# A change to a kernel

A Trainium2 kernel in raw Bass. Each change is traced through the code before it is run; then its result is given, and at the end why.

## The inputs

The reference program's inputs, by name, type and shape:

~~~text
x: float32 [3125, 256]
src: int32 [50000]
dst: int32 [50000]
L0_gnn_W: float32 [256, 256]
L0_gnn_b: float32 [256]
L1_gnn_Wq: float32 [256, 256]
L1_gnn_bq: float32 [256]
L1_gnn_Wk: float32 [256, 256]
L1_gnn_bk: float32 [256]
L1_gnn_Wv: float32 [256, 256]
L1_gnn_bv: float32 [256]
L1_gnn_Wskip: float32 [256, 256]
L1_gnn_bskip: float32 [256]
L1_gnn_Wgate: float32 [1, 768]
L1_gnn_bgate: float32 [1]
L1_gnn_ln_w: float32 [256]
L1_gnn_ln_b: float32 [256]
L1_gnn_prelu_a: float32 []
L2_gnn_weight: float32 [256, 256]
L2_gnn_attn_l: float32 [4, 64]
L2_gnn_attn_r: float32 [4, 64]
L3_gnn_W1: float32 [256, 256]
L3_gnn_b1: float32 [256]
L3_gnn_W2: float32 [256, 256]
L3_gnn_b2: float32 [256]
~~~

## The kernel

This version passes the check below. Parts that the changes do not touch are left out, as marked.

~~~python
from contextlib import ExitStack
import concourse.bass as bass
from concourse import mybir
F32 = mybir.dt.float32
BF16 = mybir.dt.bfloat16
I32 = mybir.dt.int32
ALU = mybir.AluOpType
ACT = mybir.ActivationFunctionType
X_AXIS = mybir.AxisListType.X
P = 128
N = 3125
E = 50000
D = 256
H = 4
HD = D // H
NT = 26
USED = -(-N // P)
TAIL = N - (USED - 1) * P
ROWS = 392
FULL_ROWS = E // P
PAD_ROW = ROWS - 1
PAD_DST = 1 << 20
NW = 416
WG = 104
GRP = 8
RING = 2 * GRP
ITER = NW // RING
AW = D + 2 * H
BIG = 1.0e30
EPS = 1e-5
NPAIR = NT // 2
TABLES = 4
SW = D + 1
def gnn_kernel(nc, x, edges, edges_t, w_all, w_l2, bias, attn, wgate, scalars, out):
    ctx = ExitStack()
    with ctx:
        def sb(name, shape, dt=F32):
            return ctx.enter_context(nc.sbuf_tensor(name, shape, dt))
        def sem(name):
            return ctx.enter_context(nc.semaphore(name))
        def table(name, width):
            return nc.dram_tensor(name, [NT * P, width], F32).ap()
        y0_table = table("y0_table", D)
        q_table = table("q_table", D)
        v_table = table("v_table", D)
        l2_table = table("l2_table", AW)
        al_table = table("al_table", H)
        sums = [nc.dram_tensor(f"sums{n}", [NT * P + P, SW], F32).ap() for n in range(TABLES)]
        edge_rows = nc.dram_tensor("edge_rows", [ROWS, 2 * P], I32).ap()
        src_rows = nc.dram_tensor("src_rows", [NW, P], F32).ap()
        feat = sb("feat", [P, NT, D])
        acc = [sb(f"acc{n}", [P, NT, AW]) for n in range(2)]
        aux = sb("aux", [P, NT, D])
        ring = sb("ring", [P, RING, D + H])
        mask = sb("mask", [P, 2, GRP, P])
        maskT = sb("maskT", [P, GRP, P])
        pairs = sb("pairs", [P, 2 * GRP * P])
        w_sb = sb("w_sb", [P, 2, 7 * D])
        w2_sb = sb("w2_sb", [P, 2, AW])
        bias_bc = sb("bias_bc", [P, 9 * D])
        wgate_bc = sb("wgate_bc", [P, 3 * D])
        scal_bc = sb("scal_bc", [P, 2])
        stage = sb("stage", [P, 2, D])
        xT = sb("xT", [P, 2, 2, P])
        ident = sb("ident", [P, P])
        ones = sb("ones", [P, P])
# ... lines 67 to 91 left out
        dsq = sb("dsq", [P, NT])
        dinv = sb("dinv", [P, NT])
# ... lines 94 to 101 left out
        mv = sb("mv", [P, NT, 2])
        sd = sb("sd", [P, NT])
        rstd = sb("rstd", [P, NT])
        small = sb("small", [P, 4, NT])
        ral = sb("ral", [P, NT, H])
        alpha = sb("alpha", [P, NT, H])
        den4 = sb("den4", [P, NT, H])
        eps_col = sb("eps_col", [P, 1])
# ... lines 110 to 113 left out
        spare_row = sb("spare_row", [P, 1])
        def within(tensor, at, shape, dt=F32):
            words = 1
            for n in shape[1:]:
                words *= n
            flat = tensor[:] if len(tensor.shape) == 2 else tensor[:].rearrange("p t f -> p (t f)")
            flat = flat[0:shape[0], at:at + words]
            flat = flat if dt == F32 else flat.bitcast(dt)
            names = "xyz"[:len(shape) - 1]
            sizes = dict(zip(names, shape[1:]))
            sizes.pop(names[0])
            return flat.rearrange(f"p ({' '.join(names)}) -> p {' '.join(names)}", **sizes) if len(names) > 1 else flat
        NB = NW // 32
# ... lines 127 to 178 left out
        ps = ctx.enter_context(nc.psum_tensor("ps", [P, 8, 512], F32))
        ps_flat = ps[:].rearrange("p b c -> p (b c)")
        in_edges, in_x, in_w = sem("in_edges"), sem("in_x"), sem("in_w")
        rows_got, l2_got, out_stored = sem("rows_got"), sem("l2_got"), sem("out_stored")
        y0_stored, qv_stored, l2_stored, rows_stored = (sem("y0_stored"), sem("qv_stored"),
                                                      sem("l2_stored"), sem("rows_stored"))
        zeros_ready, cleared = sem("zeros_ready"), sem("cleared")
        row_in = [sem(f"row_in{n}") for n in range(2)]
        summed_in = [sem(f"summed_in{n}") for n in range(TABLES)]
# ... lines 188 to 193 left out
        var_ready, rooted, feat_ready = sem("var_ready"), sem("rooted"), sem("feat_ready")
        logit_ready, gate_ready = sem("logit_ready"), sem("gate_ready")
        l2_logits, l2_exps = sem("l2_logits"), sem("l2_exps")
        y0_ready, qv_ready, ks_ready = sem("y0_ready"), sem("qv_ready"), sem("ks_ready")
        l2_ready, y3_ready, out_ready = sem("l2_ready"), sem("y3_ready"), sem("out_ready")
        dinv_ready = sem("dinv_ready")
        runs_cleared, in_runs, falls_ready = sem("runs_cleared"), sem("in_runs"), sem("falls_ready")
# ... lines 201 to 212 left out
        staged = sem("staged")
        turned = sem("turned")
        xT_ready = sem("xT_ready")
        projected = sem("projected")
        evacuated = sem("evacuated")
        block_turned, block_out = sem("block_turned"), sem("block_out")
        AGG0, SCORE, ATT, SPREAD = range(4)
        mask_ready = [sem(f"mask_ready{n}") for n in range(4)]
        summed = {n: sem(f"summed{n}") for n in (AGG0, ATT)}
        added = {n: sem(f"added{n}") for n in (AGG0, ATT)}
        maskT_full = {n: sem(f"maskT_full{n}") for n in (SCORE, SPREAD)}
        maskT_ready = {n: sem(f"maskT_ready{n}") for n in (SCORE, SPREAD)}
        prod_ready = sem("prod_ready")
        k_ready, scored = sem("k_ready"), sem("scored")
        ev_ready = sem("ev_ready")
        same_made, idx_steps = sem("same_made"), sem("idx_steps")
        same_ready, dup_full, idx_ready = sem("same_ready"), sem("dup_full"), sem("idx_ready")
        row_full, row_out, group_in = sem("row_full"), sem("row_out"), sem("group_in")
        chunk_used, tri_ready, srcf_ready = sem("chunk_used"), sem("tri_ready"), sem("srcf_ready")
        XW, QV, K, SKIP, L2P, L3P = range(6)
        NGRP = NW // GRP
        GATHERS = [AGG0, SCORE, ATT]
        HALF = NT // 2
        def part(n):
            return acc[n // 2][:, (n % 2) * HALF:(n % 2 + 1) * HALF, :]
        block = ctx.enter_context(nc.Block())
        @block.sync
        def _(sp):
# ... lines 241 to 257 left out
            def store(table_ap, src, done):
                sp.dma_start(table_ap.rearrange("(t p) f -> p t f", p=P), src).then_inc(done, 16)
# ... lines 260 to 267 left out
                def load_row(row):
                    sp.dma_start(row_i, edges[row, :].rearrange("r e -> (r e)").partition_broadcast(P)
                                 ).then_inc(row_loaded, 16)
# ... lines 271 to 275 left out
            sp.wait_ge(rowsf_ready, 1)
            sp.dma_start(src_rows.rearrange("(g p) e -> p g e", p=WG), rows_f[:, :, 0:P]).then_inc(rows_stored, 16)
            sp.wait_ge(y0_ready, HALF + 1)
            store(y0_table, aux[:], y0_stored)
            sp.wait_ge(qv_ready, 1)
            store(q_table, acc[0][:, :, 0:D], qv_stored)
            store(v_table, acc[1][:, :, 0:D], qv_stored)
            sp.wait_ge(l2_ready, 1)
            store(l2_table, acc[0][:], l2_stored)
            with nc.allow_non_contiguous_dma(reason="16 bytes of each node, once"):
                store(al_table, acc[0][:, :, D + H:AW], l2_stored)
            def load_sources(start_row, half):
                sp.dma_start(src_row[:, half, :, :].rearrange("p w e -> p (w e)"),
                             src_rows[start_row, :].rearrange("w e -> (w e)").partition_broadcast(P)
                             ).then_inc(row_in[half], 16)
            sp.wait_ge(srcf_ready, 1)
            sp.wait_ge(rows_stored, 16)
            load_sources(slice(0, GRP), 0)
            load_sources(slice(GRP, 2 * GRP), 1)
# ... lines 295 to 318 left out
        def _(pool):
# ... lines 320 to 346 left out
                def put_edges(n):
                    pool.sem_inc(pool_steps, 1)
                    pool.indirect_dma_start(out=edge_rows.rearrange("r (e s) -> (r e) s", s=2), in_=pair_i[0:n, :],
                                            out_offset=bass.IndirectOffsetOnAxis(ap=rank_i[0:n, :], axis=0),
                                            in_offset=None).then_inc(edge_put, 16)
# ... lines 352 to 363 left out
            def gathers(loop, table_ap, free, per_group, later):
                before = GATHERS.index(loop) * NGRP
                with pool.Fori(0, ITER) as i:
                    for half in range(2):
                        pool.wait_ge(free, i * (2 * per_group) + (half * per_group + later))
                        pool.sem_inc(pool_steps, 1)
                        pool.tensor_copy(idx_stage[:, half, :],
                                         srcT[:, bass.ds(i * RING + half * GRP, GRP)]).then_inc(idx_staged, 1)
                        pool.wait_ge(idx_staged, i * 2 + (before + half + 1))
                        pool.sem_inc(pool_steps, 1)
                        for j in range(GRP):
                            slot = half * GRP + j
                            pool.indirect_dma_start(
                                out=ring[:, slot, 0:D], out_offset=None, in_=table_ap,
                                in_offset=bass.IndirectOffsetOnAxis(ap=idx_stage[:, half, j:j + 1], axis=0),
                            ).then_inc(got[slot], 16)
            pool.wait_ge(y0_stored, 16)
            gathers(AGG0, y0_table, summed[AGG0], GRP, GRP)
            pool.wait_ge(qv_stored, 32)
            gathers(SCORE, q_table, scored, 4, 0)
            pool.wait_ge(scored, 4 + NW // 2)
            gathers(ATT, v_table, summed[ATT], GRP, GRP)
            pool.wait_ge(l2_stored, 32)
            for t in range(USED):
                pool.indirect_dma_start(out=acc[1][:, t, :], out_offset=None, in_=l2_table,
# ... lines 389 to 415 left out
        def _(act):
            act.wait_ge(const_ready, 9)
            def turn_nodes(proj, features):
                base = proj * NT
                act.wait_ge(feat_ready, features)
                with act.Fori(0, NPAIR) as i:
                    for a in range(2):
                        nc.scalar.copy(stage[:, a, :], feat[:, bass.ds(i * 2 + a, 1), :]
                                       .rearrange("p a b -> p (a b)")).then_inc(staged, 1)
                    for a in range(2):
                        act.wait_ge(turned, i * 2 + (base + a + 1))
                        act.wait_ge(projected, i * 2 + (base + a + 1))
                        nc.scalar.copy(xT[:, a, :, :].rearrange("p k n -> p (k n)"),
                                       ps[:, a, 0:2 * P]).then_inc(xT_ready, 1)
            def blocks_out(first, dst):
                for g in range(NB):
                    act.wait_ge(block_turned, first + g + 1)
                    src = ps[:, (first + g) % 2, 0:P]
                    if len(dst(g).shape) == 3:
                        src = src.rearrange("p (w h) -> p w h", h=H)
                    nc.scalar.copy(dst(g), src).then_inc(block_out, 1)
            def root(n):
                act.wait_ge(var_ready, n)
                nc.scalar.activation(sd[:], mv[:, :, 1], ACT.Sqrt, bias=eps_col[:, 0:1]).then_inc(rooted, 1)
            act.sem_inc(evacuated, 2)
            act.wait_ge(in_x, 32)
            with act.Fori(0, NPAIR) as i:
# ... lines 443 to 445 left out
                for a in range(2):
                    act.wait_ge(turned, i * 2 + (a + 1))
                    act.wait_ge(projected, i * 2 + (a + 1))
                    nc.scalar.copy(xT[:, a, :, :].rearrange("p k n -> p (k n)"),
                                   ps[:, a, 0:2 * P]).then_inc(xT_ready, 1)
                for a in range(2):
                    act.wait_ge(projected, i * 2 + (a + 3))
                    nc.scalar.copy(aux[:, bass.ds(i * 2 + a, 1), :].rearrange("p a b -> p (a b)"),
                                   ps[:, 2 + a, 0:D]).then_inc(evacuated, 1)
            act.wait_ge(deg_ready, 1)
            nc.scalar.activation(dsq[:], deg[:], ACT.Sqrt, bias=ones[:, 0:1]).then_inc(deg_rooted, 1)
            act.wait_ge(dinv_ready, 1)
            act.wait_ge(evacuated, 2 + NT)
            for t in range(HALF, NT):
                nc.scalar.mul(aux[:, t, :], aux[:, t, :], dinv[:, t:t + 1]).then_inc(y0_ready, 1)
            blocks_out(0, lambda g: turnedT[:, g, :])
            root(1)
            turn_nodes(QV, 1)
            turn_nodes(K, 1)
            act.sem_inc(maskT_ready[SCORE], 2)
            with act.Fori(0, NGRP) as g:
                for half in range(2):
                    act.wait_ge(maskT_full[SCORE], g * 2 + (half + 1))
                    act.wait_ge(k_ready, g * 4 + 4)
                    nc.scalar.copy(maskT[:, half * 4:half * 4 + 4, :].rearrange("p a b -> p (a b)"),
                                   ps[:, half, :]).then_inc(maskT_ready[SCORE], 1)
            blocks_out(NB, lambda g: turnedT[:, g, :])
            act.wait_ge(less_m, 1)
            nc.scalar.activation(turnedT, turnedT, ACT.Exp, scale=HD ** -0.5).then_inc(exps_ready, 1)
            blocks_out(2 * NB, lambda g: score[:, g * 32:g * 32 + 32, :])
            with act.Fori(0, NT) as t:
                nc.scalar.copy(stage[:, 0, :], feat[:, bass.ds(t, 1), :]
                               .rearrange("p a b -> p (a b)")).then_inc(staged, 1)
                act.wait_ge(turned, t + (SKIP * NT + 1))
                nc.scalar.copy(xT[:, 0, :, :].rearrange("p k n -> p (k n)"),
                               ps[:, 0, 0:2 * P]).then_inc(xT_ready, 1)
                act.wait_ge(projected, t + (SKIP * NT + 3))
                nc.scalar.copy(aux[:, bass.ds(t, 1), :].rearrange("p a b -> p (a b)"),
                               ps[:, 1, 0:D]).then_inc(evacuated, 1)
            act.wait_ge(logit_ready, 1)
            nc.scalar.activation(small[:, 2, :], small[:, 0, :], ACT.Sigmoid,
                                 bias=scal_bc[:, 1:2]).then_inc(gate_ready, 1)
            root(2)
            root(3)
            turn_nodes(L2P, 2)
            act.wait_ge(l2_logits, 1)
            nc.scalar.activation(alpha[:], ral[:], ACT.Exp).then_inc(l2_exps, 1)
            root(4)
            turn_nodes(L3P, 3)
            act.sem_inc(maskT_ready[SPREAD], 2)
            act.sem_inc(row_out, 4)
            with act.Fori(0, ITER) as i:
                for side in range(2):
                    for half in range(2):
                        act.wait_ge(maskT_full[SPREAD], i * 4 + (side * 2 + half + 1))
                        act.wait_ge(row_full, i * RING + side * GRP)
                        nc.scalar.copy(maskT[:, half * 4:half * 4 + 4, :].rearrange("p a b -> p (a b)"),
                                       ps[:, half, :]).then_inc(maskT_ready[SPREAD], 1)
                    act.wait_ge(group_in, i * 2 + side)
                    for j in range(GRP):
                        act.wait_ge(row_full, i * RING + (side * GRP + j + 1))
                        nc.scalar.copy(ring[:, side * GRP + j, 0:SW], ps[:, 2 + j % 4, 0:SW]).then_inc(row_out, 1)
            root(5)
            root(6)
        @block.tensor
        def _(pe):
            pe.wait_ge(const_ready, 9)
            pe.wait_ge(ones_ready, 1)
            pe.sem_inc(projected, 2)
            def project(proj, w, c0, n):
                base = proj * NT
                with pe.Fori(0, NPAIR) as i:
                    for a in range(2):
                        pe.wait_ge(staged, i * 2 + (base + a + 1))
                        pe.transpose(ps[:, a, 0:P], stage[:, a, 0:P], ident[:])
                        pe.transpose(ps[:, a, P:2 * P], stage[:, a, P:2 * P], ident[:]).then_inc(turned, 1)
                    for a in range(2):
                        pe.wait_ge(xT_ready, i * 2 + (base + a + 1))
                        pe.wait_ge(evacuated, i * 2 + (base + a + 1))
                        pe.matmul(ps[:, 2 + a, 0:n], xT[:, a, 0, :], w[:, 0, c0:c0 + n], start=True, stop=False)
                        pe.matmul(ps[:, 2 + a, 0:n], xT[:, a, 1, :], w[:, 1, c0:c0 + n],
                                  start=False, stop=True).then_inc(projected, 1)
            def turn_blocks(first, src):
                for g in range(NB):
                    if first + g >= 2:
                        pe.wait_ge(block_out, first + g - 1)
                    pe.transpose(ps[:, (first + g) % 2, 0:P], src(g), ident[:]).then_inc(block_turned, 1)
            def spread_ends(n):
                pe.wait_ge(ends_ready, n)
                for side in range(2):
                    mm = pe.matmul(ps[:, 2 + side, 0:NW], same_head[:],
                                   ends[:, side, :, :].rearrange("p b n -> p (b n)"), start=True, stop=True)
                mm.then_inc(ends_spread, 1)
            def aggregate(loop, banks, width, beside=None):
                before = GATHERS.index(loop) * ITER * 16
                pe.sem_inc(summed[loop], RING)
                with pe.Fori(0, ITER) as i:
                    for half in range(2):
                        pe.wait_ge(mask_ready[loop], i * 2 + (half + 1))
                        for j in range(GRP):
                            slot = half * GRP + j
                            if loop == ATT:
                                pe.wait_ge(ev_ready, i * GRP + (half * 4 + j // 2 + 1))
                            else:
                                pe.wait_ge(got[slot], i * 16 + (before + 16))
                            pe.wait_ge(added[loop], i * RING + (slot + 1))
                            pe.matmul(ps[:, 8 - banks + j % banks, 0:width], mask[:, half, j, :],
                                      ring[:, slot, 0:width],
                                      start=True, stop=True).then_inc(summed[loop], 1)
                            if beside and j % 2 == 1:
                                beside(i, half * 4 + j // 2)
            def turn_masks(loop, i, half):
                pe.wait_ge(mask_ready[loop], i * 2 + (half + 1))
                pe.wait_ge(maskT_ready[loop], i * 4 + (2 * half + 2))
                for j in range(GRP):
                    tr = pe.transpose(ps[:, j // 4, (j % 4) * P:(j % 4 + 1) * P], mask[:, half, j, :], ident[:])
                    if j % 4 == 3:
                        tr.then_inc(maskT_full[loop], 1)
                pe.wait_ge(maskT_ready[loop], i * 4 + (2 * half + 4))
            pe.matmul(ps[:, 7, 0:NT], zero_b, zero_b[:, 0:NT], start=True, stop=False, skip_group_check=True)
            def count(i, group):
                pe.wait_ge(place_ready, i * 4 + (group + 1))
                for j in range(GRP):
                    mm = pe.matmul(ps[:, 7, 0:NT], at_place[:, group, j, :],
                                   in_tile[:, bass.ds(i * (4 * GRP) + group * GRP + j, 1), :]
                                   .rearrange("p a b -> p (a b)"),
                                   start=False, stop=False, skip_group_check=True)
                mm.then_inc(counted, 1)
# ... lines 574 to 603 left out
                def look_up(n):
                    pe.matmul(ps[0:n, 4, 0:NT], place_hotT[:, 0:n], next_rank, start=True, stop=True)
                    pe.matmul(ps[:, 5, 0:NT], place_hot[0:n, :], tile_hot[0:n, :], start=True,
                              stop=True).then_inc(looked_up, 1)
# ... lines 608 to 621 left out
            tr.then_inc(rowsT_ready, 1)
            pe.wait_ge(evacuated, 2 + NT)
            pe.wait_ge(keys_ready, 1)
            turn_blocks(0, lambda g: key4[:, g * 32:g * 32 + 32, :].rearrange("p a b -> p (a b)"))
            spread_ends(1)
            pe.wait_ge(y0_stored, 16)
            pe.wait_ge(starts_ready, 1)
            aggregate(AGG0, 8, D)
            pe.wait_ge(added[AGG0], 8 + NW)
            project(QV, w_sb, D, 2 * D)
            project(K, w_sb, 3 * D, D)
            pe.wait_ge(ks_ready, 1)
            pe.sem_inc(k_ready, 4)
            tile_regs = [pe.alloc_register(f"k_tile{j}") for j in range(GRP)]
            with pe.Fori(0, ITER) as i:
                for half in range(2):
# ... lines 638 to 640 left out
                    for j in range(GRP):
# ... lines 642 to 645 left out
                                       start=True, stop=True)
                        if j % 2 == 1:
                            mm.then_inc(k_ready, 1)
            pe.wait_ge(scored, 4 + NW // 2)
            turn_blocks(NB, lambda g: score[:, g * 32:g * 32 + 32, :].rearrange("p a b -> p (a b)"))
            spread_ends(2)
            pe.wait_ge(block_out, 2 * NB)
            pe.wait_ge(exps_ready, 1)
            turn_blocks(2 * NB, lambda g: turnedT[:, g, :])
            def skip(t, step):
                if step == 0:
                    pe.wait_ge(staged, t + (SKIP * NT + 1))
                    pe.wait_ge(xT_ready, t + SKIP * NT)
                    pe.transpose(ps[:, 0, 0:P], stage[:, 0, 0:P], ident[:])
                    pe.transpose(ps[:, 0, P:2 * P], stage[:, 0, P:2 * P], ident[:]).then_inc(turned, 1)
                elif step == 4:
                    pe.wait_ge(xT_ready, t + (SKIP * NT + 1))
                    pe.wait_ge(evacuated, t + (SKIP * NT + 2))
                    pe.matmul(ps[:, 1, 0:D], xT[:, 0, 0, :], w_sb[:, 0, 4 * D:5 * D], start=True, stop=False)
                    pe.matmul(ps[:, 1, 0:D], xT[:, 0, 1, :], w_sb[:, 1, 4 * D:5 * D], start=False, stop=False)
                    pe.matmul(ps[:, 1, 0:D], ones[0:1, :], bias_bc[0:1, 4 * D:5 * D], start=False,
                              stop=True).then_inc(projected, 1)
            aggregate(ATT, 4, D + H, skip)
            pe.wait_ge(added[ATT], 4 + NW)
            project(L2P, w2_sb, 0, AW)
            project(L3P, w_sb, 5 * D, 2 * D)
            pe.wait_ge(y3_ready, 1)
            with pe.Fori(0, ITER) as i:
                for half in range(2):
# ... lines 675 to 677 left out
                    pe.wait_ge(same_ready, i * 2 + (half + 1))
                    pe.wait_ge(maskT_ready[SPREAD], i * 4 + (2 * half + 2))
                    for j in range(GRP):
                        mm = pe.matmul(ps[:, j // 4, (j % 4) * P:(j % 4 + 1) * P], mask[:, half, j, :],
# ... lines 682 to 695 left out
        def _(v):
            chain = [0]
            def link(ins):
                chain[0] += 1
                ins.then_inc(dve_seq, 1)
                v.wait_ge(dve_seq, chain[0])
            def bias(n, count=1):
                return bias_bc[:, n * D:(n + count) * D]
            def over_tiles(row, tiles=NT):
                return row.unsqueeze(1).to_broadcast([P, tiles, row.shape[-1]])
# ... lines 706 to 746 left out
            with v.If_ne(unsorted, 0):
                sort_step = sem("sort_step")
                made = [0]
                def then(ins, j=None):
                    made[0] += 1
                    ins.then_inc(sort_step, 1)
                    v.wait_ge(sort_step, made[0] if j is None else j * STEPS + made[0])
# ... lines 754 to 757 left out
                STEPS = 9
# ... lines 759 to 826 left out
            def evacuate(proj, write):
                base = proj * NT
                with v.Fori(0, NPAIR) as i:
                    for a in range(2):
                        v.wait_ge(projected, i * 2 + (base + a + 3))
                        write(a, lambda t: t[:, bass.ds(i * 2 + a, 1), :].rearrange("p a b -> p (a b)")
                              ).then_inc(evacuated, 1)
                v.wait_ge(evacuated, 2 + base + NT)
# ... lines 835 to 843 left out
            def make_mask(loop, slot, at):
                shape3 = [P, GRP, P]
                return v.tensor_tensor(mask[:, slot, :, :], iota_d[:].unsqueeze(1).to_broadcast(shape3),
                                       dstl[:, at].unsqueeze(2).to_broadcast(shape3),
                                       ALU.is_equal).then_inc(mask_ready[loop], 1)
            def mask_loop(loop, slot_free, per_group, later, group):
                make_mask(loop, 0, slice(0, GRP))
                with v.Fori(0, ITER) as i:
                    for half in range(2):
                        v.wait_ge(slot_free, i * (2 * per_group) + (half * per_group + later))
                        make_mask(loop, 1 - half, bass.ds(i * RING + (half + 1) * GRP, GRP))
                        if group:
                            group(i, half)
            def per_node(col, width=D):
                return col.unsqueeze(2).to_broadcast([P, NT, width])
# ... lines 859 to 875 left out
            def spread_ends(rows, n):
                for side, e in enumerate((0, P - 1)):
                    ins = v.tensor_tensor(ends[:, side, :, :], lane[:].unsqueeze(1).to_broadcast([P, NB, 32]),
                                          rows[:, :, e].unsqueeze(2).to_broadcast([P, NB, 32]), ALU.mult)
                ins.then_inc(ends_ready, 1)
                v.wait_ge(ends_spread, n)
            first, last = ps[:, 2, 0:NW], ps[:, 3, 0:NW]
# ... lines 883 to 889 left out
            link(v.tensor_tensor(one_seg[:], one_seg[:], last, ALU.not_equal))
            link(v.tensor_scalar(one_seg[:], one_seg[:], -BIG, None, ALU.mult))
            v.sem_inc(starts_ready, 1)
            link(v.memset(acc[1][:], 0.0))
            tile_regs = [v.alloc_register(f"add_tile{j}") for j in range(GRP)]
            def add_group(loop, i, half, width, full, free, bank):
                v.load(tile_regs, tile_i[0:1, bass.ds(i * RING + half * GRP, GRP)])
                for j in range(GRP):
                    t = v.snap(tile_regs[j], min_val=0, max_val=NT - 1)
                    n = half * GRP + j
                    v.wait_ge(summed[loop], i * RING + (full + n + 1))
                    v.wait_ge(added[loop], i * RING + (free + n - 1))
                    into = acc[j % 2][:, bass.ds(t, 1), 0:width].rearrange("p a b -> p (a b)")
                    v.tensor_tensor(into, into, ps[:, bank(j), 0:width], ALU.add).then_inc(added[loop], 1)
            def aggregate(loop):
                v.sem_inc(added[loop], 8)
                mask_loop(loop, summed[loop], GRP, 2 * GRP,
                          lambda i, half: add_group(loop, i, half, D, RING, 8, lambda j: j))
                v.wait_ge(added[loop], 8 + NW)
            norms = [0]
            def layernorm(src, dst, tiles=NT):
                norms[0] += 1
                for t in range(tiles):
                    ins = v.bn_stats(stats[:, t, :], src[:, t, :])
                link(ins)
                for t in range(tiles):
                    ins = v.bn_aggr(mv[:, t, :], stats[:, t, :])
                link(ins)
                v.sem_inc(var_ready, 1)
                v.wait_ge(rooted, norms[0])
                link(v.reciprocal(rstd[:], sd[:]))
                for t in range(tiles):
                    ins = v.tensor_scalar(dst[:, t, :], src[:, t, :], mv[:, t, 0:1], rstd[:, t:t + 1],
                                          ALU.subtract, ALU.mult)
                link(ins)
            a0, a1 = acc[0][:, :, 0:D], acc[1][:, :, 0:D]
            v.wait_ge(y0_stored, 16)
            aggregate(AGG0)
            link(v.tensor_tensor(a0, a0, a1, ALU.add))
            link(v.tensor_tensor(a0, a0, per_node(dinv[:]), ALU.mult))
            link(v.tensor_tensor(a0, a0, over_tiles(bias(0)), ALU.add))
            link(v.scalar_tensor_tensor(out=a0, in0=a0, scalar=0.0, in1=feat[:], op0=ALU.max, op1=ALU.add))
            layernorm(a0, feat[:])
            v.sem_inc(feat_ready, 1)
            def pair_out(first, second, n):
                def write(a, at):
                    v.tensor_tensor(at(first), ps[:, 2 + a, 0:D], bias(n), ALU.add)
                    return v.tensor_tensor(at(second), ps[:, 2 + a, D:2 * D], bias(n + 1), ALU.add)
                return write
            evacuate(QV, pair_out(a0, a1, 1))
            v.sem_inc(qv_ready, 1)
            evacuate(K, lambda a, at: v.tensor_tensor(at(aux), ps[:, 2 + a, 0:D], bias(3), ALU.add))
            v.sem_inc(ks_ready, 1)
            def scores(i, half):
                for q in range(4):
                    slot = half * GRP + 2 * q
                    for n in range(2):
                        v.wait_ge(got[slot + n], i * 16 + (ITER * 16 + 16))
                    v.wait_ge(k_ready, i * 8 + (4 + half * 4 + q + 1))
                    v.wait_ge(scored, i * 8 + (half * 4 + q + 3))
                    chain_at = i * 8 + (half * 4 + q + 1)
                    v.tensor_tensor(prod[:, q % 2, :].rearrange("p (a b) -> p a b", a=2),
                                    ps[:, 2 + q, :].rearrange("p (a b) -> p a b", a=2),
                                    ring[:, slot:slot + 2, 0:D],
                                    ALU.mult).then_inc(prod_ready, 1)
                    v.wait_ge(prod_ready, chain_at)
                    v.tensor_reduce(score[:, bass.ds(i * RING + slot, 2), :].rearrange("p a h -> p (a h)"),
                                    prod[:, q % 2, :].rearrange("p (g d) -> p g d", d=HD), X_AXIS,
                                    ALU.add).then_inc(scored, 1)
            v.sem_inc(scored, 4)
            mask_loop(SCORE, maskT_full[SCORE], 2, 0, scores)
            v.wait_ge(scored, 4 + NW // 2)
            v.wait_ge(qv_stored, 32)
            v.wait_ge(block_out, 2 * NB)
            flat = lambda t: t.rearrange("p g e -> p (g e)")
            def row_maxima(values):
                link(v.tensor_tensor_scan(flat(runT), starts[:, 0:NB * P], flat(values), -BIG, ALU.add, ALU.max))
                link(v.tensor_tensor_scan(flat(runT)[:, ::-1], starts[:, 1:][:, ::-1], flat(runT)[:, ::-1], -BIG,
                                          ALU.add, ALU.max))
# ... lines 969 to 1070 left out
            def l3_out(a, at):
                v.tensor_copy(at(acc0_features), ps[:, 2 + a, 0:D])
                return v.tensor_tensor(at(aux), ps[:, 2 + a, D:2 * D], bias(7), ALU.add)
# ... lines 1074 to 1081 left out
            def make_same(side, at):
                v.tensor_tensor(same, src_row[:, side, :, :], srcf[:, at].unsqueeze(2).to_broadcast(shape3),
                                ALU.is_equal).then_inc(same_made, 1)
# ... lines 1085 to 1122 left out
def kernel(**inputs):
# ... lines 1124 to 1135 left out
    bias = np.concatenate([f[n] for n in ("L0_gnn_b", "L1_gnn_bq", "L1_gnn_bv", "L1_gnn_bk", "L1_gnn_bskip",
                                          "L1_gnn_ln_w", "L1_gnn_ln_b", "L3_gnn_b1", "L3_gnn_b2")])
# ... lines 1138 to 1146 left out
    aps = [nc.dram_tensor(k, a.shape, mybir.dt.from_np(a.dtype), kind="ExternalInput").ap()
           for k, a in arrays.items()]
    out = nc.dram_tensor("out", (N, D), F32, kind="ExternalOutput").ap()
# ... lines 1150 to 1152 left out
~~~

## The check

Each version is built for the chip and then run in the instruction-level simulator with its race detector on. The run must end, and the outputs must be finite and agree with the reference within bounds. A version can fail by a data race, a semaphore race, a deadlock, NaN or inf, wrong values, a read of memory that it has not written, or a refusal by the build. The simulator fills memory that was never written with NaN and refuses most reads of bytes that still belong to an earlier tile. The race detector takes semaphore waits and drains, with what follows from them, as order. Queue order serves between TensorE's matmuls and transposes, except in the row-tile case below; on another engine it does not order a compute instruction's write after an earlier compute instruction's read, whatever the distance. It also counts as data races, when nothing orders them, two engines on one PSUM bank and 32-partition quadrant, reads included; two matmuls from different row tiles of one tiling mode into one bank and quadrant; and two Pool instructions in which different Q7 cores both read or both write the same 16 partitions, the cores being counted from each operand's start partition. A wait on an engine's compute instruction covers its earlier compute instructions. Most reads of SBUF or PSUM bytes last written under another tensor's name are refused, padding included.

## Change 1, to the kernel above

~~~diff
--- before.py
+++ after.py
@@ -31,6 +31,20 @@
 NPAIR = NT // 2
 TABLES = 4
 SW = D + 1
+def ds(at, count):
+    return slice(at, at + count) if isinstance(at, int) else bass.ds(at, count)
+def pipeline(engine, steps):
+    lead, lag = max(a for a, _ in steps), min(a for a, _ in steps)
+    def peeled(rounds):
+        for i in rounds:
+            for ahead, step in steps:
+                if 0 <= i + ahead < NPAIR:
+                    step(i + ahead)
+    peeled(range(-lead, -lag))
+    with engine.Fori(0, NPAIR - lead + lag) as i:
+        for ahead, step in steps:
+            step(i + (ahead - lag))
+    peeled(range(NPAIR - lead, NPAIR - lag))
 def gnn_kernel(nc, x, edges, edges_t, w_all, w_l2, bias, attn, wgate, scalars, out):
     ctx = ExitStack()
     with ctx:
@@ -102,6 +116,10 @@
         mv = sb("mv", [P, NT, 2])
         sd = sb("sd", [P, NT])
         rstd = sb("rstd", [P, NT])
+        less_mean = sb("less_mean", [P, NT])
+        feature_sums = sb("feature_sums", [P, 2])
+        square_sums = sb("square_sums", [P, 2])
+        shift = sb("shift", [P, NT])
         small = sb("small", [P, 4, NT])
         ral = sb("ral", [P, NT, H])
         alpha = sb("alpha", [P, NT, H])
@@ -180,8 +198,8 @@
         ps_flat = ps[:].rearrange("p b c -> p (b c)")
         in_edges, in_x, in_w = sem("in_edges"), sem("in_x"), sem("in_w")
         rows_got, l2_got, out_stored = sem("rows_got"), sem("l2_got"), sem("out_stored")
-        y0_stored, qv_stored, l2_stored, rows_stored = (sem("y0_stored"), sem("qv_stored"),
-                                                      sem("l2_stored"), sem("rows_stored"))
+        y0_stored, q_stored, v_stored = sem("y0_stored"), sem("q_stored"), sem("v_stored")
+        l2_stored, rows_stored = sem("l2_stored"), sem("rows_stored")
         zeros_ready, cleared = sem("zeros_ready"), sem("cleared")
         row_in = [sem(f"row_in{n}") for n in range(2)]
         summed_in = [sem(f"summed_in{n}") for n in range(TABLES)]
@@ -194,7 +212,7 @@
         var_ready, rooted, feat_ready = sem("var_ready"), sem("rooted"), sem("feat_ready")
         logit_ready, gate_ready = sem("logit_ready"), sem("gate_ready")
         l2_logits, l2_exps = sem("l2_logits"), sem("l2_exps")
-        y0_ready, qv_ready, ks_ready = sem("y0_ready"), sem("qv_ready"), sem("ks_ready")
+        y0_ready = sem("y0_ready")
         l2_ready, y3_ready, out_ready = sem("l2_ready"), sem("y3_ready"), sem("out_ready")
         dinv_ready = sem("dinv_ready")
         runs_cleared, in_runs, falls_ready = sem("runs_cleared"), sem("in_runs"), sem("falls_ready")
@@ -215,6 +233,9 @@
         xT_ready = sem("xT_ready")
         projected = sem("projected")
         evacuated = sem("evacuated")
+        merged, relued, summed_up = sem("merged"), sem("relued"), sem("summed_up")
+        mean_made, squared, sd_made = sem("mean_made"), sem("squared"), sem("sd_made")
+        rstd_made, scale_made, kept = sem("rstd_made"), sem("scale_made"), sem("kept")
         block_turned, block_out = sem("block_turned"), sem("block_out")
         AGG0, SCORE, ATT, SPREAD = range(4)
         mask_ready = [sem(f"mask_ready{n}") for n in range(4)]
@@ -229,10 +250,15 @@
         same_ready, dup_full, idx_ready = sem("same_ready"), sem("dup_full"), sem("idx_ready")
         row_full, row_out, group_in = sem("row_full"), sem("row_out"), sem("group_in")
         chunk_used, tri_ready, srcf_ready = sem("chunk_used"), sem("tri_ready"), sem("srcf_ready")
-        XW, QV, K, SKIP, L2P, L3P = range(6)
+        XW, Q, K, V, SKIP, L2P, L3P = range(7)
         NGRP = NW // GRP
         GATHERS = [AGG0, SCORE, ATT]
+        squares = within(pairs, 2 * D, [P, 2, D])
         HALF = NT // 2
+        def one(t, tile):
+            return t[:, ds(tile, 1), 0:D].rearrange("p a b -> p (a b)")
+        def two(t, p, width=D):
+            return t[:, ds(p * 2, 2), 0:width]
         def part(n):
             return acc[n // 2][:, (n % 2) * HALF:(n % 2 + 1) * HALF, :]
         block = ctx.enter_context(nc.Block())
@@ -277,9 +303,14 @@
             sp.dma_start(src_rows.rearrange("(g p) e -> p g e", p=WG), rows_f[:, :, 0:P]).then_inc(rows_stored, 16)
             sp.wait_ge(y0_ready, HALF + 1)
             store(y0_table, aux[:], y0_stored)
-            sp.wait_ge(qv_ready, 1)
-            store(q_table, acc[0][:, :, 0:D], qv_stored)
-            store(v_table, acc[1][:, :, 0:D], qv_stored)
+            with sp.Fori(0, NPAIR) as p:
+                sp.wait_ge(evacuated, p * 2 + (Q * NT + 4))
+                sp.dma_start(q_table.rearrange("(t p) f -> p t f", p=P)[:, bass.ds(p * 2, 2), :],
+                             acc[0][:, bass.ds(p * 2, 2), 0:D]).then_inc(q_stored, 16)
+            with sp.Fori(0, NT) as t:
+                sp.wait_ge(evacuated, t + (V * NT + 3))
+                sp.dma_start(v_table.rearrange("(t p) f -> p t f", p=P)[:, bass.ds(t, 1), :],
+                             acc[1][:, bass.ds(t, 1), 0:D]).then_inc(v_stored, 16)
             sp.wait_ge(l2_ready, 1)
             store(l2_table, acc[0][:], l2_stored)
             with nc.allow_non_contiguous_dma(reason="16 bytes of each node, once"):
@@ -379,9 +410,16 @@
                             ).then_inc(got[slot], 16)
             pool.wait_ge(y0_stored, 16)
             gathers(AGG0, y0_table, summed[AGG0], GRP, GRP)
-            pool.wait_ge(qv_stored, 32)
+            pool.sem_inc(kept, 2)
+            with pool.Fori(0, NPAIR) as p:
+                for a in range(2):
+                    pool.wait_ge(staged, p * 2 + (Q * NT + a + 1))
+                    pool.tensor_copy(feat[:, bass.ds(p * 2 + a, 1), :].rearrange("p a b -> p (a b)"),
+                                     stage[:, a, :]).then_inc(kept, 1)
+            pool.wait_ge(q_stored, 16 * NPAIR)
             gathers(SCORE, q_table, scored, 4, 0)
             pool.wait_ge(scored, 4 + NW // 2)
+            pool.wait_ge(v_stored, 16 * NT)
             gathers(ATT, v_table, summed[ATT], GRP, GRP)
             pool.wait_ge(l2_stored, 32)
             for t in range(USED):
@@ -417,7 +455,10 @@
             act.wait_ge(const_ready, 9)
             def turn_nodes(proj, features):
                 base = proj * NT
-                act.wait_ge(feat_ready, features)
+                if features:
+                    act.wait_ge(feat_ready, features)
+                else:
+                    act.wait_ge(kept, 2 + NT)
                 with act.Fori(0, NPAIR) as i:
                     for a in range(2):
                         nc.scalar.copy(stage[:, a, :], feat[:, bass.ds(i * 2 + a, 1), :]
@@ -459,39 +500,78 @@
             for t in range(HALF, NT):
                 nc.scalar.mul(aux[:, t, :], aux[:, t, :], dinv[:, t:t + 1]).then_inc(y0_ready, 1)
             blocks_out(0, lambda g: turnedT[:, g, :])
-            root(1)
-            turn_nodes(QV, 1)
-            turn_nodes(K, 1)
+            def deviation(u, src):
+                def step(p):
+                    act.wait_ge(mean_made, p + (u * NPAIR + 1))
+                    act.wait_ge(sd_made, p + u * NPAIR)
+                    for a in range(2):
+                        ins = nc.scalar.activation(squares[:, a, :], one(src, p * 2 + a), ACT.Square,
+                                                   bias=less_mean[:, ds(p * 2 + a, 1)],
+                                                   accum_out=square_sums[:, a:a + 1])
+                    ins.then_inc(squared, 1)
+                    act.wait_ge(squared, p + (u * NPAIR + 1))
+                    nc.scalar.activation(sd[:, ds(p * 2, 2)], square_sums[:], ACT.Sqrt, scale=1.0 / D,
+                                         bias=eps_col[:, 0:1]).then_inc(sd_made, 1)
+                return step
+            def normalise_to_stage(u, proj, src):
+                def step(p):
+                    act.wait_ge(scale_made, p + (u * NPAIR + 1))
+                    for a in range(2):
+                        act.wait_ge(turned, p * 2 + (proj * NT + a - 1))
+                        act.wait_ge(kept, p * 2 + (u * NT + a + 1))
+                        nc.scalar.activation(stage[:, a, :], one(src, p * 2 + a), ACT.Identity,
+                                             scale=rstd[:, ds(p * 2 + a, 1)],
+                                             bias=shift[:, ds(p * 2 + a, 1)]).then_inc(staged, 1)
+                return step
+            def turned_out(proj):
+                def step(p):
+                    for a in range(2):
+                        act.wait_ge(turned, p * 2 + (proj * NT + a + 1))
+                        act.wait_ge(projected, p * 2 + (proj * NT + a + 1))
+                        nc.scalar.copy(xT[:, a, :, :].rearrange("p k n -> p (k n)"),
+                                       ps[:, a, 0:2 * P]).then_inc(xT_ready, 1)
+                return step
+            pipeline(act, [(1, deviation(0, acc[0])), (0, normalise_to_stage(0, Q, acc[0])),
+                           (-1, turned_out(Q))])
+            turn_nodes(K, 0)
             act.sem_inc(maskT_ready[SCORE], 2)
-            with act.Fori(0, NGRP) as g:
-                for half in range(2):
-                    act.wait_ge(maskT_full[SCORE], g * 2 + (half + 1))
-                    act.wait_ge(k_ready, g * 4 + 4)
-                    nc.scalar.copy(maskT[:, half * 4:half * 4 + 4, :].rearrange("p a b -> p (a b)"),
-                                   ps[:, half, :]).then_inc(maskT_ready[SCORE], 1)
+            with act.Fori(0, ITER) as i:
+                for side in range(2):
+                    for half in range(2):
+                        act.wait_ge(maskT_full[SCORE], i * 4 + (side * 2 + half + 1))
+                        act.wait_ge(k_ready, i * 8 + (side * 4 + 4))
+                        nc.scalar.copy(maskT[:, half * 4:half * 4 + 4, :].rearrange("p a b -> p (a b)"),
+                                       ps[:, half, :]).then_inc(maskT_ready[SCORE], 1)
+                    if side == 0:
+                        nc.scalar.copy(stage[:, 0, :], one(feat, i)).then_inc(staged, 1)
+                    else:
+                        act.wait_ge(turned, i + (V * NT + 1))
+                        nc.scalar.copy(xT[:, 0, :, :].rearrange("p k n -> p (k n)"),
+                                       ps[:, 6, 0:2 * P]).then_inc(xT_ready, 1)
+                        act.wait_ge(projected, i + (V * NT + 3))
+                        nc.scalar.copy(one(acc[1], i), ps[:, 7, 0:D]).then_inc(evacuated, 1)
+            act.wait_ge(v_stored, 16 * NT)
             blocks_out(NB, lambda g: turnedT[:, g, :])
             act.wait_ge(less_m, 1)
             nc.scalar.activation(turnedT, turnedT, ACT.Exp, scale=HD ** -0.5).then_inc(exps_ready, 1)
             blocks_out(2 * NB, lambda g: score[:, g * 32:g * 32 + 32, :])
             with act.Fori(0, NT) as t:
-                nc.scalar.copy(stage[:, 0, :], feat[:, bass.ds(t, 1), :]
-                               .rearrange("p a b -> p (a b)")).then_inc(staged, 1)
+                nc.scalar.copy(stage[:, 0, :], one(feat, t)).then_inc(staged, 1)
                 act.wait_ge(turned, t + (SKIP * NT + 1))
                 nc.scalar.copy(xT[:, 0, :, :].rearrange("p k n -> p (k n)"),
                                ps[:, 0, 0:2 * P]).then_inc(xT_ready, 1)
                 act.wait_ge(projected, t + (SKIP * NT + 3))
-                nc.scalar.copy(aux[:, bass.ds(t, 1), :].rearrange("p a b -> p (a b)"),
-                               ps[:, 1, 0:D]).then_inc(evacuated, 1)
+                nc.scalar.copy(one(aux, t), ps[:, 1, 0:D]).then_inc(evacuated, 1)
             act.wait_ge(logit_ready, 1)
             nc.scalar.activation(small[:, 2, :], small[:, 0, :], ACT.Sigmoid,
                                  bias=scal_bc[:, 1:2]).then_inc(gate_ready, 1)
+            root(1)
             root(2)
-            root(3)
-            turn_nodes(L2P, 2)
+            turn_nodes(L2P, 1)
             act.wait_ge(l2_logits, 1)
             nc.scalar.activation(alpha[:], ral[:], ACT.Exp).then_inc(l2_exps, 1)
-            root(4)
-            turn_nodes(L3P, 3)
+            root(3)
+            turn_nodes(L3P, 2)
             act.sem_inc(maskT_ready[SPREAD], 2)
             act.sem_inc(row_out, 4)
             with act.Fori(0, ITER) as i:
@@ -505,8 +585,8 @@
                     for j in range(GRP):
                         act.wait_ge(row_full, i * RING + (side * GRP + j + 1))
                         nc.scalar.copy(ring[:, side * GRP + j, 0:SW], ps[:, 2 + j % 4, 0:SW]).then_inc(row_out, 1)
+            root(4)
             root(5)
-            root(6)
         @block.tensor
         def _(pe):
             pe.wait_ge(const_ready, 9)
@@ -628,9 +708,40 @@
             pe.wait_ge(starts_ready, 1)
             aggregate(AGG0, 8, D)
             pe.wait_ge(added[AGG0], 8 + NW)
-            project(QV, w_sb, D, 2 * D)
+            def turn(proj):
+                def step(p):
+                    for a in range(2):
+                        pe.wait_ge(staged, p * 2 + (proj * NT + a + 1))
+                        pe.wait_ge(xT_ready, p * 2 + (proj * NT + a - 1))
+                        pe.transpose(ps[:, a, 0:P], stage[:, a, 0:P], ident[:])
+                        pe.transpose(ps[:, a, P:2 * P], stage[:, a, P:2 * P], ident[:]).then_inc(turned, 1)
+                return step
+            def product(proj, w, c0, n):
+                def step(p):
+                    for a in range(2):
+                        pe.wait_ge(xT_ready, p * 2 + (proj * NT + a + 1))
+                        pe.wait_ge(evacuated, p * 2 + (proj * NT + a + 1))
+                        pe.matmul(ps[:, 2 + a, 0:n], xT[:, a, 0, :], w[:, 0, c0:c0 + n], start=True, stop=False)
+                        pe.matmul(ps[:, 2 + a, 0:n], xT[:, a, 1, :], w[:, 1, c0:c0 + n],
+                                  start=False, stop=True).then_inc(projected, 1)
+                return step
+            pipeline(pe, [(0, turn(Q)), (-1, product(Q, w_sb, D, D))])
             project(K, w_sb, 3 * D, D)
-            pe.wait_ge(ks_ready, 1)
+            def beside(proj, c0, its_bias, t, half, bank):
+                if half == 0:
+                    pe.wait_ge(staged, t + (proj * NT + 1))
+                    pe.wait_ge(xT_ready, t + proj * NT)
+                    pe.transpose(ps[:, bank, 0:P], stage[:, 0, 0:P], ident[:])
+                    pe.transpose(ps[:, bank, P:2 * P], stage[:, 0, P:2 * P], ident[:]).then_inc(turned, 1)
+                else:
+                    pe.wait_ge(xT_ready, t + (proj * NT + 1))
+                    pe.wait_ge(evacuated, t + (proj * NT + 2))
+                    to = ps[:, bank + 1, 0:D]
+                    pe.matmul(to, xT[:, 0, 0, :], w_sb[:, 0, c0:c0 + D], start=True, stop=False)
+                    pe.matmul(to, xT[:, 0, 1, :], w_sb[:, 1, c0:c0 + D], start=False, stop=False)
+                    pe.matmul(to, ones[0:1, :], bias_bc[0:1, its_bias * D:(its_bias + 1) * D], start=False,
+                              stop=True).then_inc(projected, 1)
+            pe.wait_ge(evacuated, 2 + (K + 1) * NT)
             pe.sem_inc(k_ready, 4)
             tile_regs = [pe.alloc_register(f"k_tile{j}") for j in range(GRP)]
             with pe.Fori(0, ITER) as i:
@@ -646,6 +757,7 @@
                                        start=True, stop=True)
                         if j % 2 == 1:
                             mm.then_inc(k_ready, 1)
+                    beside(V, 2 * D, 2, i, half, 6)
             pe.wait_ge(scored, 4 + NW // 2)
             turn_blocks(NB, lambda g: score[:, g * 32:g * 32 + 32, :].rearrange("p a b -> p (a b)"))
             spread_ends(2)
@@ -653,18 +765,8 @@
             pe.wait_ge(exps_ready, 1)
             turn_blocks(2 * NB, lambda g: turnedT[:, g, :])
             def skip(t, step):
-                if step == 0:
-                    pe.wait_ge(staged, t + (SKIP * NT + 1))
-                    pe.wait_ge(xT_ready, t + SKIP * NT)
-                    pe.transpose(ps[:, 0, 0:P], stage[:, 0, 0:P], ident[:])
-                    pe.transpose(ps[:, 0, P:2 * P], stage[:, 0, P:2 * P], ident[:]).then_inc(turned, 1)
-                elif step == 4:
-                    pe.wait_ge(xT_ready, t + (SKIP * NT + 1))
-                    pe.wait_ge(evacuated, t + (SKIP * NT + 2))
-                    pe.matmul(ps[:, 1, 0:D], xT[:, 0, 0, :], w_sb[:, 0, 4 * D:5 * D], start=True, stop=False)
-                    pe.matmul(ps[:, 1, 0:D], xT[:, 0, 1, :], w_sb[:, 1, 4 * D:5 * D], start=False, stop=False)
-                    pe.matmul(ps[:, 1, 0:D], ones[0:1, :], bias_bc[0:1, 4 * D:5 * D], start=False,
-                              stop=True).then_inc(projected, 1)
+                if step % 4 == 0:
+                    beside(SKIP, 4 * D, 4, t, step // 4, 0)
             aggregate(ATT, 4, D + H, skip)
             pe.wait_ge(added[ATT], 4 + NW)
             project(L2P, w2_sb, 0, AW)
@@ -890,7 +992,7 @@
             link(v.tensor_tensor(one_seg[:], one_seg[:], last, ALU.not_equal))
             link(v.tensor_scalar(one_seg[:], one_seg[:], -BIG, None, ALU.mult))
             v.sem_inc(starts_ready, 1)
-            link(v.memset(acc[1][:], 0.0))
+            link(v.tensor_tensor(acc[1][:, :, 0:D], over_tiles(bias(0)), per_node(dsq[:]), ALU.mult))
             tile_regs = [v.alloc_register(f"add_tile{j}") for j in range(GRP)]
             def add_group(loop, i, half, width, full, free, bank):
                 v.load(tile_regs, tile_i[0:1, bass.ds(i * RING + half * GRP, GRP)])
@@ -925,21 +1027,45 @@
             a0, a1 = acc[0][:, :, 0:D], acc[1][:, :, 0:D]
             v.wait_ge(y0_stored, 16)
             aggregate(AGG0)
-            link(v.tensor_tensor(a0, a0, a1, ALU.add))
-            link(v.tensor_tensor(a0, a0, per_node(dinv[:]), ALU.mult))
-            link(v.tensor_tensor(a0, a0, over_tiles(bias(0)), ALU.add))
-            link(v.scalar_tensor_tensor(out=a0, in0=a0, scalar=0.0, in1=feat[:], op0=ALU.max, op1=ALU.add))
-            layernorm(a0, feat[:])
-            v.sem_inc(feat_ready, 1)
-            def pair_out(first, second, n):
-                def write(a, at):
-                    v.tensor_tensor(at(first), ps[:, 2 + a, 0:D], bias(n), ALU.add)
-                    return v.tensor_tensor(at(second), ps[:, 2 + a, D:2 * D], bias(n + 1), ALU.add)
-                return write
-            evacuate(QV, pair_out(a0, a1, 1))
-            v.sem_inc(qv_ready, 1)
+            def merge(p):
+                v.tensor_tensor(two(acc[0], p), two(acc[0], p), two(acc[1], p), ALU.add).then_inc(merged, 1)
+            def negated_mean(u):
+                def step(p):
+                    v.wait_ge(summed_up, p + (u * NPAIR + 1))
+                    v.tensor_scalar(less_mean[:, ds(p * 2, 2)], feature_sums[:], -1.0 / D, None,
+                                    ALU.mult).then_inc(mean_made, 1)
+                return step
+            def scale(u):
+                def step(p):
+                    v.wait_ge(sd_made, p + (u * NPAIR + 1))
+                    v.reciprocal(rstd[:, ds(p * 2, 2)], sd[:, ds(p * 2, 2)]).then_inc(rstd_made, 1)
+                    v.wait_ge(rstd_made, p + (u * NPAIR + 1))
+                    v.scalar_tensor_tensor(out=shift[:, ds(p * 2, 2)], in0=less_mean[:, ds(p * 2, 2)], scalar=1.0,
+                                           in1=rstd[:, ds(p * 2, 2)], op0=ALU.mult,
+                                           op1=ALU.mult).then_inc(scale_made, 1)
+                return step
+            def residual(p):
+                v.wait_ge(relued, p + 1)
+                for a in range(2):
+                    t = p * 2 + a
+                    ins = v.scalar_tensor_tensor(out=one(acc[0], t), in0=one(acc[0], t), scalar=1.0,
+                                                 in1=one(feat, t), op0=ALU.mult, op1=ALU.add,
+                                                 accum_out=feature_sums[:, a:a + 1])
+                ins.then_inc(summed_up, 1)
+            def relu_scaled(p):
+                v.wait_ge(merged, p + 1)
+                for a in range(2):
+                    ins = v.tensor_scalar(one(acc[0], p * 2 + a), one(acc[0], p * 2 + a),
+                                          dinv[:, ds(p * 2 + a, 1)], 0.0, ALU.mult, ALU.max)
+                ins.then_inc(relued, 1)
+            def q_out(p):
+                for a in range(2):
+                    v.wait_ge(projected, p * 2 + (Q * NT + a + 3))
+                    v.tensor_tensor(one(acc[0], p * 2 + a), ps[:, 2 + a, 0:D], bias(1),
+                                    ALU.add).then_inc(evacuated, 1)
+            pipeline(v, [(2, merge), (2, relu_scaled), (1, residual), (1, negated_mean(0)), (0, scale(0)), (-2, q_out)])
+            v.wait_ge(evacuated, 2 + (Q + 1) * NT)
             evacuate(K, lambda a, at: v.tensor_tensor(at(aux), ps[:, 2 + a, 0:D], bias(3), ALU.add))
-            v.sem_inc(ks_ready, 1)
             def scores(i, half):
                 for q in range(4):
                     slot = half * GRP + 2 * q
@@ -959,7 +1085,7 @@
             v.sem_inc(scored, 4)
             mask_loop(SCORE, maskT_full[SCORE], 2, 0, scores)
             v.wait_ge(scored, 4 + NW // 2)
-            v.wait_ge(qv_stored, 32)
+            v.wait_ge(v_stored, 16 * NT)
             v.wait_ge(block_out, 2 * NB)
             flat = lambda t: t.rearrange("p g e -> p (g e)")
             def row_maxima(values):
~~~

### Trace

1. The diff in order.
   - Helpers `ds` and `pipeline`.
   - New SBUF: `less_mean`, `shift`, `feature_sums`, `square_sums`, with `squares` in `pairs`.
   - `qv_stored` splits into `q_stored` and `v_stored`; `qv_ready` and `ks_ready` go; nine pipeline semaphores come.
   - Projections are renumbered XW, Q, K, V, SKIP, L2P, L3P = 0..6.
   - SP stores q per pair and v per tile.
   - Pool copies `stage` into `feat`.
   - Scalar normalises into `stage`, and evacuates V inside the score loop.
   - `root` and `feat_ready` arguments drop by one.
   - PE pipelines Q, and runs V in banks 6 and 7 through `beside`.
   - Vector seeds `acc[1]` with bias times `dsq`, and runs the merge/normalise pipeline.

2. `pipeline` bounds, with NPAIR = 13.
   - Vector has lead 2, lag -2: peeled rounds -2..1, a loop of 9 for rounds 2..10, then 11..14. `step(i + (ahead - lag))` at i=0 gives merge(4), which is round 2 plus 2.
   - Scalar: -1..0, a loop of 11, then 12..13. PE: 0, a loop of 12, then 13.
   - Every step sees 0..12 once.

3. Arithmetic. The seed gives (sum + b·dsq)·dinv = sum·dinv + b. Then max 0, plus `feat`, less the mean, square sum over D, sqrt with eps, reciprocal, and shift = -mean·rstd. This equals the removed chain. `pair_out` used biases 1 and 2; `q_out` uses 1 and `beside(V, 2 * D, 2, ...)` uses 2 with columns 2D..3D. The values agree.

4. Is `feature_sums` rewritten before `negated_mean` has read it? Vector queue order does not order a write after an earlier read.
   - Round 1 issues merge(3) and waits `merged` >= 4 in `relu_scaled(3)`. Merge(3) was issued after the mean(1) of round 0, so that wait covers the read before residual(2) writes.
   - Round 11 has no merge. Before residual(12), round 10 ran mean(11) and then `scale(10)`, which waits `rstd_made` >= 11 on a reciprocal issued after mean(11). That wait covers the read.

5. Scalar side of the statistics. `deviation(p)` waits `mean_made` p+1, hence finished residual data, and `sd_made` >= p, so the Sqrt of pair p-1 has read `square_sums` before it is rewritten. `squared` orders the accumulators before the Sqrt. `scale(p)` reads `less_mean` after `sd_made`, which follows `mean_made`. These close.

6. `stage`, `feat` and Pool.
   - After XW, `turned` is 26. Normalise p=0 waits 25 and 26; p=1, a=0 waits 27, the first Q transpose.
   - `kept` starts at 2; p=0 waits 1 and 2, p=1, a=0 waits 3, the first Pool copy. Both readers of a slot are done before rewriting.
   - Pool writes `feat` pair p after `staged`, which follows `scale_made`, which is issued after residual(p) read `feat`.
   - All Pool operands start at partition 0, so each Q7 core keeps its own 16 partitions; GPSIMD touches only SBUF here.
   - K staging waits `kept` 28 = 2+26. Later Vector readers of `feat` follow through Scalar and `evacuated`.

7. Q on PE.
   - Turn p=1, a=0 waits `xT_ready` 27, the copy out of bank 0 for pair 0. Turned_out p=1, a=0 waits `projected` 29 = 2+26+1, so `xT[:, 0]` is free.
   - Product p=1 waits `evacuated` 29, `q_out` of pair 0, so bank 2 is free.
   - `q_out(p)` overwrites `acc[0]` only after `projected`, which follows Scalar's read for `stage`.
   - The first K transpose into bank 0 waits `staged` 53, issued by Scalar after turned_out(12), so it covers that bank read.

8. Can the three pipelines wait in a ring? Vector round j's `q_out(j-2)` needs product(j-2), in PE round j-1 after turn(j-1). That needs norm(j-1), with scale(j-1) from Vector round j-1, and turned_out(j-2). Scalar reaches both after dev(j), whose mean(j) came in Vector round j-1. Product(j-2) needs `q_out(j-3)`, also earlier. Merges do not wait on later engines. Tail rounds only drop steps. No cycle.

9. Stores.
   - SP p=0 waits `evacuated` 30 = 2+26+2; p=12 waits 54. V t=0 waits 81 = 2+78+1; t=25 waits 106.
   - Pool waits `q_stored` 208 = 16·13, and `v_stored` 416 = 16·26. Only full totals are waited on, which avoids the shared-semaphore trap the Trainium skill's DMA page describes.
   - Vector's K increments and Scalar's V increments do not mix: PE waits 2+78 = 80 before the score loop.

10. V inside the score loop; ITER = 26 = NT.
    - `maskT_full` at i*4+side*2+half+1 and `k_ready` at i*8+side*4+4 equal the old counts with g = 2i+side.
    - i=0, half 0: PE waits `staged` 79 and `xT_ready` 78. Half 1: `xT_ready` 79 and `evacuated` 80; `projected` becomes 81, which Scalar awaits.
    - i=13: 92, 91; then 92, 93; Scalar awaits 94. i=25: 104, 103; 104, 105; 106.
    - Bank 6 is reused only after the earlier `xT_ready`, bank 7 only after `evacuated`. Vector's scores use `2 + q`, banks 2..5, and `maskT` uses 0 and 1, so the PSUM collision rule in the Trainium skill's PSUM page is met.
    - Does the first V copy into `xT[:, 0]` overrun K's last product? Scalar has waited `maskT_full`, on a PE instruction after it.
    - Scalar blocks on `projected` in side 1, but PE finishes that half before it asks for the next masks. No deadlock.

11. The one-row bias matmul in `beside` writes bank 7 after two full-array matmuls. A K=1 and a K=128 operand do not form two row tiles of one tiling mode; all start at row 0. Queue order suffices.

12. Later counts. SKIP base is 104: XW, Q, K and V each add 26 to `staged`, `turned`, `xT_ready`, `projected`, `evacuated`. L2P is 130, L3P 156, as SKIP adds 26 and each projection 26. One `layernorm` and one `feat_ready` went, so `root(1..5)` and features 1 and 2 match.

13. Is anything lost with `memset(acc[1][:])`? Columns D..AW are no longer zeroed there. AGG0 adds and merges only 0:D, and V is stored only from 0:D. The clear before ATT is left out; `acc[1]` holds V by then, so a clear is needed in either version, but its width is unseen. Places of `turnedT`, `score` and `pairs`' other users are left out too. Scalar's `act.wait_ge(v_stored, 16 * NT)` before `blocks_out(NB, ...)` and Vector's same wait protect V against reuse. `squares` needs its words free between AGG0 and the scores; the layout is unseen.

14. The four new tensors hold 56 words, 224 bytes per partition; the total cannot be formed. `dsq` is written by Scalar before `dinv`. The new Vector and Scalar operands are SBUF tensors with column scalars; `accum_out` adds along the row.

15. No fault is found in the printed lines. The riskiest access is the rewrite of the single `feature_sums` after the merges end, and `v.wait_ge(rstd_made, p + (u * NPAIR + 1))` closes it. What remains is the unseen layout and the unseen clear of `acc[1]`. The forecast is a pass.

Verdict before the run: it passes the check (chance of passing: 79 in 100).

### Result

The version passed the check.

## Why change 1 passed

A near version failed with a data race:

~~~text
RaceCondition: Single-core race (core 0)
WRITE(stage) without proper synchronization with prior op READ(stage) which is Pool instruction #489, but this WRITE is only synchronized with Pool instructions through #480.
Prior Instruction I-355 :  PL TensorCopy out=[dt.float32@feat_set:R[Pool_tmp_360][[6656, 128], [1, 256]]] in=[dt.float32@stage_set:[[512, 128], [1, 256]]]  update:S[kept]++1
[cut]
~~~

From that version to this one:

~~~diff
--- before.py
+++ after.py
@@ -411,4 +411,5 @@
             pool.wait_ge(y0_stored, 16)
             gathers(AGG0, y0_table, summed[AGG0], GRP, GRP)
+            pool.sem_inc(kept, 2)
             with pool.Fori(0, NPAIR) as p:
                 for a in range(2):
@@ -458,5 +459,5 @@
                     act.wait_ge(feat_ready, features)
                 else:
-                    act.wait_ge(kept, NT)
+                    act.wait_ge(kept, 2 + NT)
                 with act.Fori(0, NPAIR) as i:
                     for a in range(2):
@@ -518,4 +519,5 @@
                     for a in range(2):
                         act.wait_ge(turned, p * 2 + (proj * NT + a - 1))
+                        act.wait_ge(kept, p * 2 + (u * NT + a + 1))
                         nc.scalar.activation(stage[:, a, :], one(src, p * 2 + a), ACT.Identity,
                                              scale=rstd[:, ds(p * 2 + a, 1)],
~~~

`stage` now has two readers: the PE transposes in `turn`, and the Pool copy of each slot into `feat`. The next normalised tile overwrites the slot, and `act.wait_ge(turned, p * 2 + (proj * NT + a - 1))` covers only the PE reader.

`act.wait_ge(kept, p * 2 + (u * NT + a + 1))` covers the Pool reader. `pool.sem_inc(kept, 2)` lets pair 0 pass at 1 and 2. Pair 1, a=0 waits 3, the first Pool copy, and a=1 waits 4, the second. Pair 12, a=1 waits 26, the copy of tile 23, the last from that slot before it. The K staging waits 2 + 26 = 28, all copies.

The near version lacked the per-slot wait and the two credits. Its message names a write of `stage` against Pool's TensorCopy from `stage` to `feat`, which updates `kept`; the write was ordered only through Pool #480, while the read was #489. The writing instruction is not printed; it is likely the Scalar activation in `normalise_to_stage`, since the near version's K staging already waited `kept` at NT. The deciding rule is the check's: only semaphore waits and drains, with what follows from them, order a write after another engine's read.

On a chip. No chip run of this version is shown, and a pass in the simulator leaves that open.

The trace in hindsight. The forecast was right. Step 6 decided it: slot reuse waits for the PE and Pool readers, with recounted values 3 and 28. Step 15 ranks `feature_sums` as riskiest, while the near run failed on `stage`, which step 6 had closed.

Step 14 is false in "The new Vector and Scalar operands are SBUF tensors": `q_out` reads `ps[:, 2 + a, 0:D]`, and the V copies read `ps` banks 6 and 7. One PSUM input is legal there.

Step 8 leaves Pool's `kept` out of its ring; Pool waits only on `staged` there, so no cycle arises. Step 10's "before it asks for the next masks" and step 13's layout and clear of `acc[1]` rested on left-out lines. The pass settles those doubts for the simulator run.

To carry over. When a change adds a second engine reading a staging buffer, check that every rewrite of a slot waits for both readers, and recount the added semaphore's starting credit for the first trip and for the wait on all copies.
